# Independent per-group row maxima joined by a reduction on VectorE, and string-driven issue orders on ScalarE and TensorE

A Trainium2 kernel in raw Bass, reviewed for correctness before it was run.

## The reference

~~~python
import numpy as np
import jax
import jax.numpy as jnp
def _softmax(x, axis=-1):
    return jax.nn.softmax(x, axis=axis)
def _gelu(x):
    return jax.nn.gelu(x, approximate=True)
def _silu(x):
    return jax.nn.silu(x)
def _sigmoid(x):
    return jax.nn.sigmoid(x)
def _layernorm(x, axis=-1, eps=1e-5):
    m = jnp.mean(x, axis=axis, keepdims=True)
    v = jnp.var(x, axis=axis, keepdims=True)
    return (x - m) / jnp.sqrt(v + eps)
def _scatter_add(tgt, idx, src, axis=0):
    return tgt.at[idx].add(src)
def _segment_sum(src, seg, n):
    return jax.ops.segment_sum(src, seg, n)
kernel_name = 'mk_adj_resnorm_d1_adj_64_1c9e1d'
def setup_inputs(seed: int = 0):
    np.random.seed(seed)
    _w = jnp.asarray
    def _rec_inputs():
        import jax
        import jax.numpy as jnp
        _gk = jax.random.key(seed)
        x = -0.0001071 + 1.001 * jax.random.normal(jax.random.fold_in(_gk, 1), (8, 3000, 64), jnp.float32)
        _w = (1.0 + jnp.arange(3000, dtype=jnp.float32)) ** -0.5
        _w = _w / _w.mean()
        _pij = jnp.clip(0.00133333 * _w[:, None] * _w[None, :], 0.0, 1.0)
        _a = jax.random.uniform(jax.random.fold_in(_gk, 2), (8, 3000, 3000)) < _pij
        _af = _a.astype(jnp.float32)
        adj = _af
        return x, adj
    x, adj = _rec_inputs()
    def _L0_gnn_setup():
        import jax, jax.numpy as jnp
        import numpy as np
        B, N, F = (2, 3000, 64)
        H, OUT, ATT = (4, 16, 16)
        DENSITY = 0.01
        key = jax.random.key(seed)
        ks = jax.random.split(key, 6)
        h = jax.random.normal(ks[0], (B, N, F), dtype=jnp.float32)
        a = (jax.random.uniform(ks[1], (B, N, N)) < DENSITY).astype(jnp.float32)
        glorot = lambda k, shape: jax.random.uniform(k, shape, jnp.float32, -1.0, 1.0) * jnp.sqrt(6.0 / (shape[-2] + shape[-1]))
        kernel = glorot(ks[2], (H, F, OUT))
        attention_kernel = glorot(ks[3], (H, F, ATT))
        attention_kernel_2 = glorot(ks[4], (H, F, ATT))
        bias = jax.random.normal(ks[5], (1, 1, H, OUT), dtype=jnp.float32) * 0.01
        return {'h': h, 'a': a, 'kernel': kernel, 'attention_kernel': attention_kernel, 'attention_kernel_2': attention_kernel_2, 'bias': bias}
    _L0_gnn_all = _L0_gnn_setup()
    _L0_gnn_in = {k: v for k, v in _L0_gnn_all.items() if k in ('kernel', 'attention_kernel', 'attention_kernel_2', 'bias', )}
    del _L0_gnn_all
    return {
        "x": x,
        "adj": adj,
        "L0_gnn_kernel": _L0_gnn_in["kernel"],
        "L0_gnn_attention_kernel": _L0_gnn_in["attention_kernel"],
        "L0_gnn_attention_kernel_2": _L0_gnn_in["attention_kernel_2"],
        "L0_gnn_bias": _L0_gnn_in["bias"],
    }
def reference(x, adj, L0_gnn_kernel, L0_gnn_attention_kernel, L0_gnn_attention_kernel_2, L0_gnn_bias):
    import jax
    import jax.numpy as jnp
    def _L0_gnn_ref(h, a, kernel, attention_kernel, attention_kernel_2, bias):
        import jax, jax.numpy as jnp
        import numpy as np
        B, N, F = (2, 3000, 64)
        H, OUT, ATT = (4, 16, 16)
        DENSITY = 0.01
        feats = jnp.einsum('bnf,hfo->bhno', h, kernel)
        f_self = jnp.einsum('bnf,hfd->hbnd', h, attention_kernel)
        f_other = jnp.einsum('bnf,hfd->hbdn', h, attention_kernel_2)
        a_h = a[None]
        scores = jnp.einsum('hbnd,hbdm->hbnm', f_self, f_other)
        masked = a_h * scores
        masked = jnp.where(masked >= 0, masked, 0.2 * masked)
        masked = masked / jnp.sqrt(jnp.float32(ATT))
        masked = masked + jnp.where(a_h == 0, jnp.float32(-1000000000.0), jnp.float32(0.0))
        attn = jax.nn.softmax(masked, axis=-1)
        attn = attn * jnp.where(a_h == 0, jnp.float32(0.0), jnp.float32(1.0))
        attn = jnp.transpose(attn, (1, 0, 2, 3))
        node_features = jnp.einsum('bhnm,bhmo->bhno', attn, feats)
        node_features = node_features + jnp.transpose(bias, (0, 2, 1, 3))
        node_features = jax.nn.relu(node_features)
        node_features = jnp.transpose(node_features, (0, 2, 1, 3))
        return node_features.reshape(-1, N, H * OUT)
    x = _layernorm(x + _L0_gnn_ref(x, adj, L0_gnn_kernel, L0_gnn_attention_kernel, L0_gnn_attention_kernel_2, L0_gnn_bias), axis=-1)
    return x
_drawn_inputs = setup_inputs
def setup_inputs(seed=0):
    import zlib
    import numpy as np
    out = dict(_drawn_inputs(seed))
    spreads = {}
    factors = {'L0_gnn_bias': 8.0}
    for name, (base, spread) in spreads.items():
        noise = np.random.default_rng([zlib.crc32(name.encode()), seed]).standard_normal(out[name].shape)
        drawn = base * np.exp(spread * noise) if base else spread * noise
        out[name] = jnp.asarray(drawn.astype(out[name].dtype))
    for name, factor in factors.items():
        out[name] = (out[name] * factor).astype(out[name].dtype)
    return out
~~~

## The kernel before

This version passed the check below.

~~~python
import concourse.bass as bass
from concourse import mybir
from contextlib import ExitStack
B, N, F = 8, 3000, 64
HEADS, OUT, ATT = 4, 16, 16
ROWS = 125
TILES = N // ROWS
PAIRS = TILES // 2
ALL_TILES = B * TILES
UNITS = ALL_TILES * HEADS
SPAN = 500
GROUPS = N // (2 * SPAN)
BLOCKS = 4
STEPS = TILES // BLOCKS
LAG = 3
POOL_COLS = 1700
COPIES = 4
PENALTY = 3.0e37
FLOOR = -1.0e30
SLOPE = 0.2
EPS = 1e-5
Q_PART = (0, 1, 2, 0, 1, 2, 0, 1)
K_PART = (0, 0, 0, 1, 1, 1, 2, 2)
VW = 32
def gat_kernel(nc, x, adj, w_feat, w_self, w_other, bias, out):
    fp32, bf16 = mybir.dt.float32, mybir.dt.bfloat16
    ALU, ACT, AX = mybir.AluOpType, mybir.ActivationFunctionType, mybir.AxisListType
    x_rows = x.rearrange("b n f -> (b n) f")
    adj_rows = adj.rearrange("b n m -> (b n) m")
    out_rows = out.rearrange("b n f -> (b n) f")
    qk_dram = nc.dram_tensor("qk_parts", [B, 2, HEADS, 3, ATT, N], bf16, kind="Internal").ap()
    v_dram = nc.dram_tensor("values", [B, HEADS, ROWS, TILES * VW], fp32, kind="Internal").ap()
    qk_rows = qk_dram.rearrange("b s h t d n -> (b s h t d) n")
    HEAD_ROWS = 3 * ATT
    ctx = ExitStack()
    with ctx:
        def sb(name, shape, dt=fp32):
            return ctx.enter_context(nc.sbuf_tensor(name, shape, dt))
        def sem(name):
            return ctx.enter_context(nc.semaphore(name))
        ident = sb("ident", [128, 128])
        stack = sb("stack", [128, VW])
        w_qk = sb("w_qk", [F, 2 * HEADS * ATT])
        w_v = sb("w_v", [F, HEADS * OUT])
        bias_rows = sb("bias_rows", [ROWS, HEADS * OUT])
        minus_half = sb("minus_half", [ROWS, 1])
        parts = sb("parts", [128, 2, 3, N], bf16)
        v_prep = sb("v_prep", [ROWS, HEADS, TILES, VW])
        k_sb = sb("k_sb", [128, HEADS, N], bf16)
        v_sb = sb("v_sb", [ROWS, HEADS, TILES, VW])
        q_sb = sb("q_sb", [128, 2, HEADS, ROWS], bf16)
        pen = sb("pen", [ROWS, 2, N])
        probs = sb("probs", [128, HEADS, N])
        relu = sb("relu", [ROWS, 2, POOL_COLS])
        rest = probs[:, 0, :]
        xT_odd = sb("xT_odd", [F, N])
        xT = [probs[0:F, 1, :], xT_odd[:, :]]
        x_all = [probs[0:ROWS, 2 + c, 0:TILES * F].rearrange("p (t f) -> p t f", t=TILES) for c in range(2)]
        probsT = sb("probsT", [ROWS, COPIES, BLOCKS * ROWS])
        group_max = sb("group_max", [ROWS, HEADS, GROUPS])
        neg_max = sb("neg_max", [ROWS, HEADS])
        shift = sb("shift", [ROWS, HEADS])
        sums = sb("sums", [128, 2, HEADS, ROWS])
        x_in = sb("x_in", [ROWS, 2, F])
        den = sb("den", [ROWS, 2, HEADS])
        attended = sb("attended", [ROWS, 2, F])
        pre = sb("pre", [ROWS, F])
        pre2 = sb("pre2", [ROWS, 2, F])
        bn = sb("bn", [ROWS, 2, 6])
        moments = sb("moments", [ROWS, 2, 2])
        spread = sb("spread", [ROWS, 2, 2])
        y_out = sb("y_out", [ROWS, 2, F])
        bank = [ctx.enter_context(nc.psum_tensor(f"bank{i}", [128, 2 if i < 2 else 1, 512], fp32))
                for i in range(6)]
        scores_ps = [bank[0], bank[1]]
        transposed_ps = [bank[2], bank[3]]
        sums_ps = bank[4]
        final_ps = bank[5]
        const_loaded = sem("const_loaded")
        const_made = sem("const_made")
        stack_made = sem("stack_made")
        x_all_loaded = [sem(f"x_all_loaded{c}") for c in range(2)]
        prep_xT = sem("prep_xT")
        prep_xT_copied = sem("prep_xT_copied")
        prep_qk = sem("prep_qk")
        prep_first = sem("prep_first")
        prep_rest = sem("prep_rest")
        prep_second = sem("prep_second")
        prep_third = sem("prep_third")
        prep_v = sem("prep_v")
        prep_v_copied = sem("prep_v_copied")
        parts_stored = [sem(f"parts_stored{c}") for c in range(2)]
        values_stored = sem("values_stored")
        k_loaded = [sem(f"k_loaded{h}") for h in range(HEADS)]
        v_loaded = [sem(f"v_loaded{h}") for h in range(HEADS)]
        q_loaded = [sem(f"q_loaded{j}") for j in range(2)]
        adj_loaded = [sem(f"adj_loaded{j}") for j in range(2)]
        x_loaded = [sem(f"x_loaded{j}") for j in range(2)]
        out_stored = [sem(f"out_stored{j}") for j in range(2)]
        pen_ready = sem("pen_ready")
        scores_ready = sem("scores_ready")
        masked_ready = sem("masked_ready")
        dve_small = sem("dve_small")
        shift_ready = sem("shift_ready")
        leaky_ready = sem("leaky_ready")
        relu_ready = sem("relu_ready")
        added_ready = sem("added_ready")
        exp_ready = sem("exp_ready")
        transposed_ready = sem("transposed_ready")
        copied_ready = sem("copied_ready")
        weighted_done = sem("weighted_done")
        sums_copied = sem("sums_copied")
        final_ready = sem("final_ready")
        den_step = sem("den_step")
        attended_ready = sem("attended_ready")
        bn_ready = sem("bn_ready")
        moments_ready = sem("moments_ready")
        out_step = sem("out_step")
        block = ctx.enter_context(nc.Block())
        def all_pairs(engine, body):
            body(0, 0, True)
            with engine.Fori(1, PAIRS) as p:
                body(0, p, False)
            with engine.Fori(1, B) as b:
                with engine.Fori(0, PAIRS) as p:
                    body(b, p, False)
        POOL_STEPS = 6
        OUT_START = 4 * POOL_STEPS
        ATTENDED_START = 1
        def all_graphs(engine, body):
            for c in range(2):
                body(c, c, c == 0)
            with engine.Fori(1, B // 2) as q:
                for c in range(2):
                    body(2 * q + c, c, False)
        def group(g):
            return slice(2 * g * SPAN, 2 * (g + 1) * SPAN)
        def alone(engine, semaphore, value):
            engine.wait_ge(const_made, 5)
            engine.wait_ge(semaphore, value)
        @block.sync
        def _(sp):
            sp.dma_start(w_qk[:, 0:64].rearrange("f (h d) -> f h d", h=HEADS),
                         w_self.rearrange("h f d -> f h d")).then_inc(const_loaded, 16)
            sp.dma_start(w_qk[:, 64:128].rearrange("f (h d) -> f h d", h=HEADS),
                         w_other.rearrange("h f d -> f h d")).then_inc(const_loaded, 16)
            sp.dma_start(w_v[:, :].rearrange("f (h d) -> f h d", h=HEADS),
                         w_feat.rearrange("h f d -> f h d")).then_inc(const_loaded, 16)
            sp.dma_start(bias_rows[:, :],
                         bias.rearrange("a b h o -> (a b) (h o)").broadcast_to([ROWS, HEADS * OUT])
                         ).then_inc(const_loaded, 16)
            def load_graph(b, c, first):
                if not (isinstance(b, int) and b < 2):
                    sp.wait_ge(prep_xT, (b - 1) * STEPS)
                sp.dma_start(x_all[c], x_rows[bass.ds(b * N, N), :].rearrange("(t p) f -> p t f", p=ROWS)
                             ).then_inc(x_all_loaded[c], 16)
            def store_graph(b, c, first):
                for t, done in ((0, prep_first), (1, prep_second), (2, prep_third)):
                    sp.wait_ge(done, (b + 1) * STEPS)
                    for side in range(2):
                        sp.dma_start(qk_dram.rearrange("b s h t d n -> (b s) h t d n")
                                     [bass.ds(2 * b + side, 1), :, t, :, :].rearrange("a h d n -> (a h) d n"),
                                     parts[64 * side:64 * side + 64, c, t, :]).then_inc(parts_stored[c], 16)
                sp.wait_ge(prep_v_copied, (b + 1) * 3)
                sp.dma_start(v_dram.rearrange("b h p c -> (b h) p c")[bass.ds(b * HEADS, HEADS), :, :]
                             .rearrange("h p c -> p h c"),
                             v_prep[:, :, :, :].rearrange("p h t c -> p h (t c)")).then_inc(values_stored, 16)
            def load_adj(b, p, j, first):
                i = b * TILES + 2 * p + j
                if not first:
                    sp.wait_ge(masked_ready, (i - 1) * (HEADS * GROUPS))
                for lo, hi in ((0, 112), (112, ROWS)):
                    sp.dma_start(pen[lo:hi, j, :], adj_rows[bass.ds(i * ROWS + lo, hi - lo), :]
                                 ).then_inc(adj_loaded[j], 16)
            load_graph(0, 0, True)
            load_graph(1, 1, True)
            for j in range(2):
                load_adj(0, 0, j, True)
            store_graph(0, 0, True)
            load_graph(2, 0, False)
            store_graph(1, 1, False)
            load_graph(3, 1, False)
            with sp.Fori(1, B // 2 - 1) as q:
                for c in range(2):
                    store_graph(2 * q + c, c, False)
                    load_graph(2 * q + c + 2, c, False)
            store_graph(B - 2, 0, False)
            sp.wait_ge(parts_stored[0], B // 2 * 6 * 16)
            sp.wait_ge(values_stored, (B - 1) * 16)
            def load_q(b, p, j):
                for lo, rows in ((0, 3 * ATT), (3 * ATT, 3 * ATT), (6 * ATT, 2 * ATT)):
                    sp.dma_start(q_sb[lo:lo + rows, j, :, :],
                                 qk_rows[bass.ds(b * (2 * HEADS * HEAD_ROWS), HEADS * HEAD_ROWS),
                                         bass.ds((2 * p + j) * ROWS, ROWS)]
                                 .rearrange("(h r) n -> r h n", h=HEADS)[0:rows, :, :]
                                 ).then_inc(q_loaded[j], 16)
            def load_k(b, first):
                for h in range(HEADS):
                    if not first:
                        sp.wait_ge(scores_ready, b * (TILES * HEADS * GROUPS) - (HEADS - 1 - h) * GROUPS)
                    for g in range(8):
                        sp.dma_start(k_sb[g * ATT:(g + 1) * ATT, h, :],
                                     qk_rows[bass.ds(b * (2 * HEADS * HEAD_ROWS)
                                                     + ((HEADS + h) * 3 + K_PART[g]) * ATT, ATT), :]
                                     ).then_inc(k_loaded[h], 16)
            def load_v(b, first):
                for h in range(HEADS):
                    if not first:
                        sp.wait_ge(weighted_done, b * (TILES * HEADS * STEPS) - (HEADS - 1 - h) * STEPS)
                    sp.dma_start(v_sb[:, h, :, :].rearrange("p t c -> p (t c)"),
                                 v_dram.rearrange("b h p c -> (b h p) c")
                                 [bass.ds((b * HEADS + h) * ROWS, ROWS), :]).then_inc(v_loaded[h], 16)
            def load_first_pair(b, first):
                if not first:
                    load_adj(b, 0, 0, False)
                load_q(b, 0, 0)
                load_k(b, first)
                if not first:
                    load_adj(b, 0, 1, False)
                load_q(b, 0, 1)
                load_v(b, first)
            def load_pairs(b):
                with sp.Fori(1, PAIRS) as p:
                    for j in range(2):
                        load_adj(b, p, j, False)
                        load_q(b, p, j)
            load_first_pair(0, True)
            store_graph(B - 1, 1, False)
            sp.wait_ge(parts_stored[1], B // 2 * 6 * 16)
            sp.wait_ge(values_stored, B * 16)
            load_pairs(0)
            with sp.Fori(1, B) as b:
                load_first_pair(b, False)
                load_pairs(b)
        @block.gpsimd
        def _(pool):
            pool.memset(ident[:, :], 0.0).then_inc(const_made, 1)
            pool.memset(minus_half[:, :], -0.5).then_inc(const_made, 1)
            pool.memset(v_prep[:, :, :, :], 0.0).then_inc(const_made, 1)
            pool.wait_ge(const_made, 3)
            pool.memset(v_prep[:, :, :, OUT:OUT + 1], 1.0).then_inc(const_made, 1)
            pool.affine_select(out=ident[:, :], in_=ident[:, :], compare_op=ALU.not_equal, fill=1.0,
                               base=0, pattern=[[-1, 128]], channel_multiplier=1).then_inc(const_made, 1)
            pool.wait_ge(const_loaded, 64)
            pool.sem_inc(out_step, OUT_START)
            for j in range(2):
                pool.dma_start(x_in[:, j, :], x_rows[j * ROWS:(j + 1) * ROWS, :]).then_inc(x_loaded[j], 16)
            def penalty(i, j, rounds):
                alone(pool, adj_loaded[j], rounds * 32)
                pool.tensor_scalar(pen[:, j, :], pen[:, j, :], -1.0, PENALTY, ALU.add, ALU.mult
                                   ).then_inc(pen_ready, 1)
            def add_relu(v, h):
                pool.wait_ge(relu_ready, v + 1)
                pool.tensor_tensor(probs[0:ROWS, h, 0:POOL_COLS], probs[0:ROWS, h, 0:POOL_COLS],
                                   relu[:, h % 2, :], ALU.add).then_inc(added_ready, 1)
            def residual(i, j, rounds, more):
                base = OUT_START + i * POOL_STEPS
                pool.wait_ge(attended_ready, i + 1 + ATTENDED_START)
                pool.wait_ge(out_step, base)
                pool.tensor_tensor(pre[:, :], attended[:, j, :], bias_rows[:, :], ALU.add).then_inc(out_step, 1)
                alone(pool, out_step, base + 1)
                pool.tensor_scalar(pre[:, :], pre[:, :], 0.0, None, ALU.max).then_inc(out_step, 1)
                pool.wait_ge(out_step, base + 2)
                pool.wait_ge(x_loaded[j], rounds * 16)
                pool.tensor_tensor(pre2[:, j, :], pre[:, :], x_in[:, j, :], ALU.add).then_inc(out_step, 1)
                pool.wait_ge(out_step, base + 3)
                if more:
                    pool.dma_start(x_in[:, j, :], x_rows[bass.ds((i + 2) * ROWS, ROWS), :]
                                   ).then_inc(x_loaded[j], 16)
            def normalised(i, j, rounds, first):
                base = OUT_START + i * POOL_STEPS
                alone(pool, moments_ready, i + 1)
                pool.tensor_scalar(spread[:, j, 0:1], moments[:, j, 1:2], EPS, None, ALU.add
                                   ).then_inc(out_step, 1)
                pool.wait_ge(out_step, base + 4)
                pool.tensor_tensor(spread[:, j, 1:2], spread[:, j, 0:1], minus_half[:, :], ALU.pow
                                   ).then_inc(out_step, 1)
                alone(pool, out_step, base + 5)
                if not first:
                    alone(pool, out_stored[j], (rounds - 1) * 16)
                pool.tensor_scalar(y_out[:, j, :], pre2[:, j, :], moments[:, j, 0:1], spread[:, j, 1:2],
                                   ALU.subtract, ALU.mult).then_inc(out_step, 1)
                pool.wait_ge(out_step, base + 6)
                pool.dma_start(out_rows[bass.ds(i * ROWS, ROWS), :], y_out[:, j, :]
                               ).then_inc(out_stored[j], 16)
            penalty(0, 0, 1)
            def pair(p, begin, end):
                for j in range(2):
                    i = 2 * p + j
                    for h in range(HEADS):
                        if not (begin and i == 0 and h == 0):
                            add_relu(i * HEADS + h - 1, (h - 1) % HEADS)
                        if h == 0 and not (begin and i < 3):
                            normalised(i - 3, 1 - j, p - 1 + j, begin and i < 5)
                        if h == 1 and not (end and j == 1):
                            penalty(i + 1, 1 - j, p + 1 + j)
                        if h == 2 and not (begin and i < 2):
                            residual(i - 2, j, p, True)
            pair(0, True, False)
            pair(1, True, False)
            pair(2, True, False)
            with pool.Fori(3, ALL_TILES // 2 - 1) as p:
                pair(p, False, False)
            pair(ALL_TILES // 2 - 1, False, True)
            add_relu(UNITS - 1, HEADS - 1)
            normalised(ALL_TILES - 3, 1, ALL_TILES // 2 - 1, False)
            for j in range(2):
                residual(ALL_TILES - 2 + j, j, ALL_TILES // 2, False)
                normalised(ALL_TILES - 2 + j, j, ALL_TILES // 2, False)
            for j in range(2):
                pool.wait_ge(out_stored[j], ALL_TILES // 2 * 16)
        @block.scalar
        def _(act):
            def project_graph(b, c, first):
                for s in range(STEPS):
                    act.wait_ge(prep_xT, b * STEPS + s + 1)
                    if s == 0 and not (isinstance(b, int) and b < 2):
                        act.wait_ge(prep_v, (b - 1) * 3)
                        act.wait_ge(prep_qk, (b - 1) * STEPS)
                    act.activation(xT[c][:, s * SPAN:(s + 1) * SPAN], bank[2 + s % 2][0:F, 0, 0:SPAN],
                                   ACT.Copy).then_inc(prep_xT_copied, 1)
                if not (isinstance(b, int) and b < 2):
                    act.wait_ge(parts_stored[c], (b - c) * (3 * 16))
                for s in range(STEPS + 1):
                    if s < STEPS:
                        act.wait_ge(prep_qk, b * STEPS + s + 1)
                        act.activation(parts[:, c, 0, s * SPAN:(s + 1) * SPAN],
                                       bank[s % 2][:, (s // 2) % 2, 0:SPAN], ACT.Copy).then_inc(prep_first, 1)
                    if s > 0:
                        act.wait_ge(prep_rest, b * STEPS + s)
                        act.activation(parts[:, c, 1, (s - 1) * SPAN:s * SPAN],
                                       rest[:, (s - 1) * SPAN:s * SPAN], ACT.Copy).then_inc(prep_second, 1)
            all_graphs(act, project_graph)
            def copy_step(v, hv, s):
                n = v * STEPS + s
                act.wait_ge(transposed_ready, n + 1)
                if not (isinstance(n, int) and n < COPIES):
                    act.wait_ge(weighted_done, n - COPIES + 1)
                act.activation(probsT[:, (2 * hv + s) % COPIES, :],
                               transposed_ps[s % 2][0:ROWS, 0, 0:BLOCKS * ROWS],
                               ACT.Copy).then_inc(copied_ready, 1)
            def exps(v, h, g):
                if g == 0:
                    act.wait_ge(shift_ready, v + 1)
                    act.wait_ge(leaky_ready, v + 1)
                    act.wait_ge(added_ready, v + 1)
                act.activation(probs[0:ROWS, h, group(g)], probs[0:ROWS, h, group(g)], ACT.Exp,
                               bias=shift[:, h:h + 1], scale=SLOPE / ATT ** 0.5).then_inc(exp_ready, 1)
            def copy_sums(v, h, i, j, wait):
                act.wait_ge(weighted_done, (v + 1) * STEPS)
                if wait:
                    act.wait_ge(final_ready, i - 1)
                act.activation(sums[:, 1 - j, h, :], sums_ps[:, 0, 0:ROWS], ACT.Copy).then_inc(sums_copied, 1)
            def position(u, i, j, h, wait, begin, end):
                n = u if begin else LAG + 2
                for g in range(GROUPS):
                    if n >= LAG and end < LAG:
                        copy_step(u - LAG, (h - LAG) % HEADS, 2 * g)
                    if g == 0 and n >= LAG + 1:
                        copy_sums(u - LAG - 1, h, i, j, wait)
                    if n >= LAG - 1 and end < LAG - 1:
                        exps(u - LAG + 1, (h - LAG + 1) % HEADS, g)
                    if n >= LAG and end < LAG:
                        copy_step(u - LAG, (h - LAG) % HEADS, 2 * g + 1)
            def pair(b, p, first):
                for j in range(2):
                    i = b * TILES + 2 * p + j
                    for h in range(HEADS):
                        position(i * HEADS + h, i, j, h, not first, first, -1)
            all_pairs(act, pair)
            for n in range(LAG + 1):
                position(UNITS + n, ALL_TILES, 0, n, True, False, n)
        @block.vector
        def _(dve):
            dve.wait_ge(const_made, 5)
            for g in range(4):
                dve.tensor_copy(stack[32 * g:32 * g + 32, :], ident[32 * g:32 * g + 32, 32 * g:32 * g + 32]
                                ).then_inc(stack_made, 1)
            def project_graph(b, c, first):
                for s in range(STEPS + 1):
                    if s < STEPS:
                        cols = slice(s * SPAN, (s + 1) * SPAN)
                        dve.wait_ge(prep_first, b * STEPS + s + 1)
                        dve.tensor_tensor(rest[:, cols], bank[s % 2][:, (s // 2) % 2, 0:SPAN],
                                          parts[:, c, 0, cols], ALU.subtract).then_inc(prep_rest, 1)
                    if s > 0:
                        cols = slice((s - 1) * SPAN, s * SPAN)
                        dve.wait_ge(prep_second, b * STEPS + s)
                        dve.tensor_tensor(parts[:, c, 2, cols], rest[:, cols], parts[:, c, 1, cols],
                                          ALU.subtract).then_inc(prep_third, 1)
                if not first:
                    dve.wait_ge(values_stored, b * 16)
                for s in range(3):
                    dve.wait_ge(prep_v, b * 3 + s + 1)
                    dve.tensor_copy(
                        v_prep[:, :, 8 * s:8 * s + 8, 0:OUT],
                        bank[4 + s % 2][0:ROWS, 0, :].rearrange("p (t h o) -> p h t o", t=8, h=HEADS)
                    ).then_inc(prep_v_copied, 1)
            all_graphs(dve, project_graph)
            dve.sem_inc(attended_ready, ATTENDED_START)
            def masked(u, i, j, h, g, start):
                if g == 0 and h == 0:
                    dve.wait_ge(pen_ready, i + 1)
                if not start:
                    dve.wait_ge(transposed_ready, (u - HEADS) * STEPS + 2 * g + 2)
                if g > 0:
                    alone(dve, masked_ready, u * GROUPS + g)
                alone(dve, scores_ready, u * GROUPS + g + 1)
                dve.tensor_tensor_reduce(
                    out=probs[0:ROWS, h, group(g)].rearrange("p (a c) -> p a c", a=2),
                    in0=scores_ps[(h * GROUPS + g) % 2][0:ROWS, :, 0:SPAN],
                    in1=pen[:, j, group(g)].rearrange("p (a c) -> p a c", a=2),
                    scale=1.0, scalar=FLOOR if g == 0 else group_max[:, h, g - 1:g], op0=ALU.add, op1=ALU.max,
                    accum_out=group_max[:, h, g:g + 1]).then_inc(masked_ready, 1)
            def leaky(h, lo, hi):
                return dve.scalar_tensor_tensor(
                    out=probs[0:ROWS, h, lo:hi], in0=probs[0:ROWS, h, lo:hi], scalar=1.0 / SLOPE,
                    in1=probs[0:ROWS, h, lo:hi], op0=ALU.mult, op1=ALU.max)
            def last_leaky(v, h):
                dve.wait_ge(masked_ready, (v + 1) * GROUPS)
                leaky(h, POOL_COLS, N).then_inc(leaky_ready, 1)
                dve.tensor_scalar(neg_max[:, h:h + 1], group_max[:, h, GROUPS - 1:GROUPS], -1.0 / ATT ** 0.5, None,
                                  ALU.mult).then_inc(dve_small, 1)
            def row_shift(v, h, start):
                dve.wait_ge(dve_small, v + 1)
                if not start:
                    dve.wait_ge(exp_ready, (v - HEADS + 1) * GROUPS)
                dve.scalar_tensor_tensor(out=shift[:, h:h + 1], in0=neg_max[:, h:h + 1], scalar=SLOPE,
                                         in1=neg_max[:, h:h + 1], op0=ALU.mult, op1=ALU.min
                                         ).then_inc(shift_ready, 1)
            def unit(u, i, j, h, start):
                before = not (start and h == 0)
                v, hv = u - 1, (h - 1) % HEADS
                masked(u, i, j, h, 0, start)
                if before:
                    last_leaky(v, hv)
                masked(u, i, j, h, 1, start)
                if before:
                    row_shift(v, hv, isinstance(v, int) and v < HEADS)
                masked(u, i, j, h, 2, start)
                if not (isinstance(u, int) and u < 2):
                    dve.wait_ge(added_ready, u - 1)
                dve.wait_ge(masked_ready, u * GROUPS + 2)
                dve.tensor_scalar(relu[:, h % 2, :], probs[0:ROWS, h, 0:POOL_COLS], 0.0,
                                  1.0 / SLOPE - 1.0, ALU.max, ALU.mult).then_inc(relu_ready, 1)
            def normalise(i, j, first):
                dve.wait_ge(final_ready, i + 2)
                if not first:
                    dve.wait_ge(out_step, OUT_START + (i - 2) * POOL_STEPS + 1)
                dve.tensor_scalar(den[:, j, :], final_ps[0:ROWS, 0, 0:HEADS * VW]
                                  .rearrange("p (h c) -> p h c", h=HEADS)[:, :, OUT], 1e-30, None, ALU.max
                                  ).then_inc(den_step, 1)
                dve.wait_ge(den_step, 2 * i + 1)
                dve.reciprocal(den[:, j, :], den[:, j, :]).then_inc(den_step, 1)
                dve.wait_ge(den_step, 2 * i + 2)
                dve.tensor_tensor(
                    attended[:, j, :].rearrange("p (h o) -> p h o", h=HEADS),
                    final_ps[0:ROWS, 0, 0:HEADS * VW].rearrange("p (h c) -> p h c", h=HEADS)[:, :, 0:OUT],
                    den[:, j, :].unsqueeze(2).broadcast_to([ROWS, HEADS, OUT]), ALU.mult
                ).then_inc(attended_ready, 1)
            def statistics(i, j):
                dve.wait_ge(out_step, OUT_START + i * POOL_STEPS + 3)
                dve.bn_stats(bn[:, j, :], pre2[:, j, :]).then_inc(bn_ready, 1)
                alone(dve, bn_ready, i + 1)
                dve.bn_aggr(moments[:, j, :], bn[:, j, :]).then_inc(moments_ready, 1)
            def pair(b, p, first):
                for j in range(2):
                    i = b * TILES + 2 * p + j
                    for h in range(HEADS):
                        unit(i * HEADS + h, i, j, h, first and j == 0)
                        if h == 0 and not first:
                            normalise(i - 2, j, False)
                        if h == HEADS - 1 and not first:
                            statistics(i - 2, j)
            all_pairs(dve, pair)
            last_leaky(UNITS - 1, HEADS - 1)
            row_shift(UNITS - 1, HEADS - 1, False)
            for j in range(2):
                normalise(ALL_TILES - 2 + j, j, False)
                statistics(ALL_TILES - 2 + j, j)
        @block.tensor
        def _(pe):
            pe.wait_ge(const_made, 5)
            pe.wait_ge(const_loaded, 64)
            def project_graph(b, c, first):
                alone(pe, x_all_loaded[c], (b - c) * 8 + 16)
                for s in range(STEPS):
                    if not (first and s < 2):
                        alone(pe, prep_xT_copied, b * STEPS + s - 1)
                    for t in range(BLOCKS):
                        last = pe.transpose(bank[2 + s % 2][0:F, 0, t * ROWS:(t + 1) * ROWS],
                                            x_all[c][:, s * BLOCKS + t, :], ident[0:ROWS, 0:ROWS])
                    last.then_inc(prep_xT, 1)
                for s in range(STEPS):
                    pe.wait_ge(prep_xT_copied, b * STEPS + s + 1)
                    if not (first and s < 4):
                        pe.wait_ge(prep_rest, b * STEPS + s - 3)
                        pe.wait_ge(prep_first, b * STEPS + s - 3)
                    pe.matmul(bank[s % 2][:, (s // 2) % 2, 0:SPAN], w_qk[:, :],
                              xT[c][:, s * SPAN:(s + 1) * SPAN], start=True, stop=True).then_inc(prep_qk, 1)
                for s in range(3):
                    if not (first and s < 2):
                        pe.wait_ge(prep_v_copied, b * 3 + s - 1)
                    for t in range(8):
                        last = pe.matmul(bank[4 + s % 2][0:ROWS, 0, t * 64:(t + 1) * 64],
                                         xT[c][:, (8 * s + t) * ROWS:(8 * s + t + 1) * ROWS], w_v[:, :],
                                         start=True, stop=True)
                    last.then_inc(prep_v, 1)
            all_graphs(pe, project_graph)
            pe.wait_ge(prep_v_copied, B * 3)
            pe.wait_ge(prep_rest, B * STEPS)
            pe.wait_ge(stack_made, 4)
            pe.sem_inc(final_ready, 1)
            def scores(u, j, h, g, b, start):
                n = u * GROUPS + g
                if g == 0:
                    pe.wait_ge(k_loaded[h], (b + 1) * (8 * 16))
                if not (start and n < 2):
                    pe.wait_ge(masked_ready, n - 1)
                for c in range(2):
                    lo = (2 * g + c) * SPAN
                    last = pe.matmul(scores_ps[(h * GROUPS + g) % 2][0:ROWS, c, 0:SPAN],
                                     q_sb[:, j, h, :], k_sb[:, h, lo:lo + SPAN], start=True, stop=True)
                last.then_inc(scores_ready, 1)
            def transposes(v, h, s):
                n = v * STEPS + s
                if s % 2 == 0:
                    pe.wait_ge(exp_ready, v * GROUPS + s // 2 + 1)
                if not (isinstance(n, int) and n < 2):
                    pe.wait_ge(copied_ready, n - 1)
                for c in range(BLOCKS):
                    m = (s * BLOCKS + c) * ROWS
                    last = pe.transpose(transposed_ps[s % 2][0:ROWS, 0, c * ROWS:(c + 1) * ROWS],
                                        probs[0:ROWS, h, m:m + ROWS], ident[0:ROWS, 0:ROWS])
                last.then_inc(transposed_ready, 1)
            def weighted(v, h, s, b):
                n = v * STEPS + s
                if s == 0:
                    if b is not None:
                        pe.wait_ge(v_loaded[h], (b + 1) * 16)
                    if not (isinstance(v, int) and v < 1):
                        pe.wait_ge(sums_copied, v)
                pe.wait_ge(copied_ready, n + 1)
                buf = (2 * h + s) % COPIES
                for c in range(BLOCKS):
                    last = pe.matmul(sums_ps[32 * c:32 * c + VW, 0, 0:ROWS], v_sb[:, h, s * BLOCKS + c, :],
                                     probsT[:, buf, c * ROWS:(c + 1) * ROWS],
                                     start=(s == 0), stop=(s == STEPS - 1), tile_position=(0, 32 * c))
                last.then_inc(weighted_done, 1)
            def final(i, j, first):
                pe.wait_ge(sums_copied, (i + 1) * HEADS)
                if not first:
                    pe.wait_ge(attended_ready, i + ATTENDED_START)
                for h in range(HEADS):
                    last = pe.matmul(final_ps[0:ROWS, 0, h * VW:(h + 1) * VW], sums[:, j, h, :], stack[:, :],
                                     start=True, stop=True)
                last.then_inc(final_ready, 1)
            def lagged(v, h, k, b, before):
                transposes(v, h, k)
                if k > 0:
                    weighted(v, h, k - 1, b)
                elif before:
                    weighted(v - 1, (h - 1) % HEADS, STEPS - 1, b)
            def pair(b, p, first):
                for j in range(2):
                    i = b * TILES + 2 * p + j
                    start = first and j == 0
                    pe.wait_ge(q_loaded[j], (b * PAIRS + p + 1) * (3 * 16))
                    for h in range(HEADS):
                        u = i * HEADS + h
                        for g in range(GROUPS):
                            lag = not (start and h < LAG)
                            bb = b if h >= LAG or j == 1 else None
                            v, hv = u - LAG, (h - LAG) % HEADS
                            for what in "TSVUW":
                                if what == "S":
                                    scores(u, j, h, g, b, start and h == 0)
                                    if h == 0 and g == 0 and not first:
                                        final(i - 2, j, False)
                                elif not lag:
                                    continue
                                elif what == "T":
                                    transposes(v, hv, 2 * g)
                                elif what == "U":
                                    transposes(v, hv, 2 * g + 1)
                                elif what == "V":
                                    if g > 0:
                                        weighted(v, hv, 2 * g - 1, bb)
                                    elif not (start and h == LAG):
                                        weighted(v - 1, (hv - 1) % HEADS, STEPS - 1, bb)
                                elif what == "W":
                                    weighted(v, hv, 2 * g, bb)
            all_pairs(pe, pair)
            final(ALL_TILES - 2, 0, False)
            for v in range(UNITS - LAG, UNITS):
                for k in range(STEPS):
                    lagged(v, v % HEADS, k, None, True)
            weighted(UNITS - 1, HEADS - 1, STEPS - 1, None)
            final(ALL_TILES - 1, 1, False)
_INS = ["x", "adj", "L0_gnn_kernel", "L0_gnn_attention_kernel", "L0_gnn_attention_kernel_2", "L0_gnn_bias"]
def kernel(**inputs):
    import numpy as _np
    import concourse.bacc as _bacc
    from concourse import mybir as _mybir
    from concourse.bass_utils import run_bass_kernel_spmd as _run
    nc = _bacc.Bacc("TRN2", target_bir_lowering=False, num_devices=1)
    arrays, args = {}, []
    for name in _INS:
        a = _np.ascontiguousarray(inputs[name])
        arrays[f"in_{name}"] = a
        args.append(nc.dram_tensor(f"in_{name}", a.shape, _mybir.dt.from_np(a.dtype), kind="ExternalInput").ap())
    out = nc.dram_tensor("out_0", (B, N, F), _mybir.dt.from_np(_np.dtype("float32")), kind="ExternalOutput").ap()
    gat_kernel(nc, *args, out)
    r = _run(nc, [arrays], core_ids=[0])
    return r.results[0]["out_0"]
~~~

## The change

Each masked score group now reduces to its own maximum from the constant `FLOOR`, so the three groups of a row no longer wait for one another. A `reduce_max` over the three results then gives the row maximum, and the scaled negative moves into `row_shift`. The exponentials get their own count `EXPS`, and the interleaving of ScalarE and TensorE work is written as `ORDER` strings so that it can be tuned.

~~~diff
--- before.py
+++ after.py
@@ -11,8 +11,9 @@
 SPAN = 500
 GROUPS = N // (2 * SPAN)
 BLOCKS = 4
 STEPS = TILES // BLOCKS
+EXPS = 3
 LAG = 3
 POOL_COLS = 1700
 COPIES = 4
 PENALTY = 3.0e37
@@ -57,8 +58,9 @@
         xT = [probs[0:F, 1, :], xT_odd[:, :]]
         x_all = [probs[0:ROWS, 2 + c, 0:TILES * F].rearrange("p (t f) -> p t f", t=TILES) for c in range(2)]
         probsT = sb("probsT", [ROWS, COPIES, BLOCKS * ROWS])
         group_max = sb("group_max", [ROWS, HEADS, GROUPS])
+        row_max = sb("row_max", [ROWS, HEADS])
         neg_max = sb("neg_max", [ROWS, HEADS])
         shift = sb("shift", [ROWS, HEADS])
         sums = sb("sums", [128, 2, HEADS, ROWS])
         x_in = sb("x_in", [ROWS, 2, F])
@@ -339,30 +341,36 @@
                 act.activation(probsT[:, (2 * hv + s) % COPIES, :],
                                transposed_ps[s % 2][0:ROWS, 0, 0:BLOCKS * ROWS],
                                ACT.Copy).then_inc(copied_ready, 1)
             def exps(v, h, g):
+                cols = slice(g * (N // EXPS), (g + 1) * (N // EXPS))
                 if g == 0:
                     act.wait_ge(shift_ready, v + 1)
                     act.wait_ge(leaky_ready, v + 1)
                     act.wait_ge(added_ready, v + 1)
-                act.activation(probs[0:ROWS, h, group(g)], probs[0:ROWS, h, group(g)], ACT.Exp,
+                act.activation(probs[0:ROWS, h, cols], probs[0:ROWS, h, cols], ACT.Exp,
                                bias=shift[:, h:h + 1], scale=SLOPE / ATT ** 0.5).then_inc(exp_ready, 1)
             def copy_sums(v, h, i, j, wait):
                 act.wait_ge(weighted_done, (v + 1) * STEPS)
                 if wait:
                     act.wait_ge(final_ready, i - 1)
                 act.activation(sums[:, 1 - j, h, :], sums_ps[:, 0, 0:ROWS], ACT.Copy).then_inc(sums_copied, 1)
+            ORDER = "CSECCECCEC"
             def position(u, i, j, h, wait, begin, end):
                 n = u if begin else LAG + 2
-                for g in range(GROUPS):
-                    if n >= LAG and end < LAG:
-                        copy_step(u - LAG, (h - LAG) % HEADS, 2 * g)
-                    if g == 0 and n >= LAG + 1:
-                        copy_sums(u - LAG - 1, h, i, j, wait)
-                    if n >= LAG - 1 and end < LAG - 1:
-                        exps(u - LAG + 1, (h - LAG + 1) % HEADS, g)
-                    if n >= LAG and end < LAG:
-                        copy_step(u - LAG, (h - LAG) % HEADS, 2 * g + 1)
+                e = c = 0
+                for what in ORDER:
+                    if what == "C":
+                        if n >= LAG and end < LAG:
+                            copy_step(u - LAG, (h - LAG) % HEADS, c)
+                        c += 1
+                    elif what == "S":
+                        if n >= LAG + 1:
+                            copy_sums(u - LAG - 1, h, i, j, wait)
+                    else:
+                        if n >= LAG - 1 and end < LAG - 1:
+                            exps(u - LAG + 1, (h - LAG + 1) % HEADS, e)
+                        e += 1
             def pair(b, p, first):
                 for j in range(2):
                     i = b * TILES + 2 * p + j
                     for h in range(HEADS):
@@ -402,30 +410,30 @@
                 if g == 0 and h == 0:
                     dve.wait_ge(pen_ready, i + 1)
                 if not start:
                     dve.wait_ge(transposed_ready, (u - HEADS) * STEPS + 2 * g + 2)
-                if g > 0:
-                    alone(dve, masked_ready, u * GROUPS + g)
                 alone(dve, scores_ready, u * GROUPS + g + 1)
                 dve.tensor_tensor_reduce(
                     out=probs[0:ROWS, h, group(g)].rearrange("p (a c) -> p a c", a=2),
                     in0=scores_ps[(h * GROUPS + g) % 2][0:ROWS, :, 0:SPAN],
                     in1=pen[:, j, group(g)].rearrange("p (a c) -> p a c", a=2),
-                    scale=1.0, scalar=FLOOR if g == 0 else group_max[:, h, g - 1:g], op0=ALU.add, op1=ALU.max,
+                    scale=1.0, scalar=FLOOR, op0=ALU.add, op1=ALU.max,
                     accum_out=group_max[:, h, g:g + 1]).then_inc(masked_ready, 1)
             def leaky(h, lo, hi):
                 return dve.scalar_tensor_tensor(
                     out=probs[0:ROWS, h, lo:hi], in0=probs[0:ROWS, h, lo:hi], scalar=1.0 / SLOPE,
                     in1=probs[0:ROWS, h, lo:hi], op0=ALU.mult, op1=ALU.max)
             def last_leaky(v, h):
                 dve.wait_ge(masked_ready, (v + 1) * GROUPS)
                 leaky(h, POOL_COLS, N).then_inc(leaky_ready, 1)
-                dve.tensor_scalar(neg_max[:, h:h + 1], group_max[:, h, GROUPS - 1:GROUPS], -1.0 / ATT ** 0.5, None,
+                dve.reduce_max(row_max[:, h:h + 1], group_max[:, h, :], AX.X).then_inc(dve_small, 1)
+            def row_shift(v, h, start):
+                dve.wait_ge(dve_small, 2 * v + 1)
+                dve.tensor_scalar(neg_max[:, h:h + 1], row_max[:, h:h + 1], -1.0 / ATT ** 0.5, None,
                                   ALU.mult).then_inc(dve_small, 1)
-            def row_shift(v, h, start):
-                dve.wait_ge(dve_small, v + 1)
+                dve.wait_ge(dve_small, 2 * v + 2)
                 if not start:
-                    dve.wait_ge(exp_ready, (v - HEADS + 1) * GROUPS)
+                    dve.wait_ge(exp_ready, (v - HEADS + 1) * EXPS)
                 dve.scalar_tensor_tensor(out=shift[:, h:h + 1], in0=neg_max[:, h:h + 1], scalar=SLOPE,
                                          in1=neg_max[:, h:h + 1], op0=ALU.mult, op1=ALU.min
                                          ).then_inc(shift_ready, 1)
             def unit(u, i, j, h, start):
@@ -523,10 +531,10 @@
                                      q_sb[:, j, h, :], k_sb[:, h, lo:lo + SPAN], start=True, stop=True)
                 last.then_inc(scores_ready, 1)
             def transposes(v, h, s):
                 n = v * STEPS + s
-                if s % 2 == 0:
-                    pe.wait_ge(exp_ready, v * GROUPS + s // 2 + 1)
+                if s * EXPS % STEPS == 0:
+                    pe.wait_ge(exp_ready, v * EXPS + s * EXPS // STEPS + 1)
                 if not (isinstance(n, int) and n < 2):
                     pe.wait_ge(copied_ready, n - 1)
                 for c in range(BLOCKS):
                     m = (s * BLOCKS + c) * ROWS
@@ -554,48 +562,49 @@
                 for h in range(HEADS):
                     last = pe.matmul(final_ps[0:ROWS, 0, h * VW:(h + 1) * VW], sums[:, j, h, :], stack[:, :],
                                      start=True, stop=True)
                 last.then_inc(final_ready, 1)
-            def lagged(v, h, k, b, before):
-                transposes(v, h, k)
-                if k > 0:
-                    weighted(v, h, k - 1, b)
-                elif before:
-                    weighted(v - 1, (h - 1) % HEADS, STEPS - 1, b)
+            ORDER = "TSWTWTSWTWTSWTW"
+            def interleaved(u, tile, j, h, b, b_values, start, finals):
+                v, hv = u - LAG, (h - LAG) % HEADS
+                lagged = not (start and h < LAG)
+                g = t = 0
+                w = -1
+                for what in ORDER:
+                    if what == "S":
+                        scores(u, j, h, g, b, start and h == 0)
+                        if h == 0 and g == 0 and finals:
+                            final(tile - 2, j, False)
+                        g += 1
+                    elif what == "T":
+                        if lagged:
+                            transposes(v, hv, t)
+                        t += 1
+                    else:
+                        if lagged and w >= 0:
+                            weighted(v, hv, w, b_values)
+                        elif lagged and not (start and h == LAG):
+                            weighted(v - 1, (hv - 1) % HEADS, STEPS - 1, b_values)
+                        w += 1
+            def trailing(v, h):
+                for s in range(STEPS):
+                    transposes(v, h, s)
+                    if s > 0:
+                        weighted(v, h, s - 1, None)
+                    else:
+                        weighted(v - 1, (h - 1) % HEADS, STEPS - 1, None)
             def pair(b, p, first):
                 for j in range(2):
                     i = b * TILES + 2 * p + j
                     start = first and j == 0
                     pe.wait_ge(q_loaded[j], (b * PAIRS + p + 1) * (3 * 16))
                     for h in range(HEADS):
                         u = i * HEADS + h
-                        for g in range(GROUPS):
-                            lag = not (start and h < LAG)
-                            bb = b if h >= LAG or j == 1 else None
-                            v, hv = u - LAG, (h - LAG) % HEADS
-                            for what in "TSVUW":
-                                if what == "S":
-                                    scores(u, j, h, g, b, start and h == 0)
-                                    if h == 0 and g == 0 and not first:
-                                        final(i - 2, j, False)
-                                elif not lag:
-                                    continue
-                                elif what == "T":
-                                    transposes(v, hv, 2 * g)
-                                elif what == "U":
-                                    transposes(v, hv, 2 * g + 1)
-                                elif what == "V":
-                                    if g > 0:
-                                        weighted(v, hv, 2 * g - 1, bb)
-                                    elif not (start and h == LAG):
-                                        weighted(v - 1, (hv - 1) % HEADS, STEPS - 1, bb)
-                                elif what == "W":
-                                    weighted(v, hv, 2 * g, bb)
+                        interleaved(u, i, j, h, b, b if h >= LAG or j == 1 else None, start, not first)
             all_pairs(pe, pair)
             final(ALL_TILES - 2, 0, False)
             for v in range(UNITS - LAG, UNITS):
-                for k in range(STEPS):
-                    lagged(v, v % HEADS, k, None, True)
+                trailing(v, v % HEADS)
             weighted(UNITS - 1, HEADS - 1, STEPS - 1, None)
             final(ALL_TILES - 1, 1, False)
 _INS = ["x", "adj", "L0_gnn_kernel", "L0_gnn_attention_kernel", "L0_gnn_attention_kernel_2", "L0_gnn_bias"]
 def kernel(**inputs):
~~~

## The check

The check is the build for the chip, then a run in the instruction-level simulator with its race detector on. The run must end, and the outputs must be finite and agree with the reference within bounds. The ways it can end:

A. it passes
B. a data race: two accesses to the same memory (SBUF, PSUM or DRAM) that nothing orders, a PSUM bank conflict among them
C. a semaphore race: a wait that different increments can meet, or an increment or clear that is not ordered with a wait and can change what the wait sees
D. deadlock or hang: instructions wait on each other for ever, whether the build finds the cycle, the simulator stops, or the run times out
E. NaN or inf turns up in an output or on the way
F. wrong values: finite, but they differ from the reference by more than the check allows
G. a read of memory that was never written or still holds another tile's data, or an access out of bounds
H. the build refuses the kernel: no space, an operand or instruction that the hardware rules do not allow, or a check of the builder such as low-precision accumulation
I. the chip stops the program with an error

## The review, before the run

**Maximum chain (VectorE), the only change of dataflow.** The old code read `group_max[:, h, g - 1:g]` as the starting scalar, so it needed the `masked_ready` self-wait for g > 0. Now `scalar=FLOOR` is an immediate for every g, and nothing in `masked` reads `group_max`.
- Each group writes its own column, so the three writes are disjoint.
- The wait sequence left for g > 0 (transposed, then `alone` on `scores_ready`) is the one g = 0 already used.

**What the removed wait might also have ordered.**
- The relu step reads columns 0..1699, which are groups 0 and 1. It still has `dve.wait_ge(masked_ready, u * GROUPS + 2)`.
- `last_leaky` still waits for `(v + 1) * GROUPS`, so `leaky` and `reduce_max` see all three groups.
- The rewrite of `probs` four units later still waits for `(u - HEADS) * STEPS + 2 * g + 2`, which covers the transposes of exactly those columns.
- TensorE refills a scores bank only after `masked_ready >= n - 1`, so masked n-2 is done. The parity `(h * GROUPS + g) % 2` equals n % 2, because a tile has 12 groups.
- SP reloads `pen` on `(i - 1) * 12`, unchanged. No reader leaned on the removed wait.

**`row_max`, `neg_max`, `shift`.**
- `reduce_max` of unit v brings `dve_small` to 2v+1, and `tensor_scalar` brings it to 2v+2. Both waits name those values.
- In `unit`, `last_leaky(v)` and `row_shift(v)` both run before the next unit's `last_leaky`, so the two increments stay paired. The final unit makes both calls after the loop, for a total of 1536.
- All increments come from VectorE, and each is waited for before the next.
- `group_max` and `row_max` are rewritten four units later. By then VectorE has waited for 2v+1 and 2v+2, so both reads have finished.
- `neg_max` is rewritten after a transposed wait that implies the exponentials of unit v-4, hence its `shift_ready`.
- `shift` is protected by `(v - HEADS + 1) * EXPS`, the count after unit v-4.

**Exponentials.** `N // EXPS` is 1000, so `cols` equals the old `group(g)`. In `transposes`, `s * EXPS % STEPS == 0` holds for s = 0, 2, 4. The waits are then 3v+1, 3v+2 and 3v+3, as before. Step s reads columns 500s to 500s+499, inside exponential s//2.

**ScalarE order.** The old loop unrolls to C0 S E0 C1, C2 E1 C3, C4 E2 C5, which is `CSECCECCEC`. The `begin` and `end` guards carry over, and the counters advance even when a step is skipped.

**TensorE order.** `TSVUW` over three groups gives T0 S0 W(-1) T1 W0, T2 S1 W1 T3 W2, T4 S2 W3 T5 W4. The new string has those 15 letters in that order.
- w starts at -1, and that slot issues the previous unit's last step, skipped for `start and h == LAG`.
- `final` still follows the first S when `finals` is true.
- The `b_values` argument is the old `bb`, and `trailing` repeats the old tail order.
- Every wait meets the same increments, so no new cycle can form.

**Space, shapes, values.** `row_max` adds 16 bytes per partition to roughly 200 KB, below the usable size of about 208 KiB that the Trainium skill's "SBUF — State Buffer" page gives. The reduction is [125, 3] to [125, 1] along the free dimension, all fp32. Every column is written before it is read. The maximum of three maxima, each floored at -1e30, equals the chained maximum exactly. Rows without neighbours still give -1e30.

**Least trusted place.** `dve.reduce_max(row_max[:, h:h + 1], group_max[:, h, :], AX.X)` is an operation this kernel had not used, with the axis passed by position. The new `2 * v + 1` waits also add a register expression. The same expression form already appears in `bass.ds(2 * b + side, 1)`, and the argument order agrees with the usual out, in, axis.

A 92%, B 2.5%, C 1%, D 1%, E 0.5%, F 1%, G 0.5%, H 1%, I 0.5%.

Forecast: A

## The result

The version passed the check.

## Which parts matter

Each of these was run through the same check:

- the change without its part at lines 354 to 407 (from `def position(u, i, j, h, wait, begin, end):`) of the kernel before: passed the check
- the change without its part at lines 413 to 427 (from `scale=1.0, scalar=FLOOR if g == 0 else group_max[:, h, g - 1:g], op0=A`) of the kernel before: failed with a data race ("RaceCondition: Single-core race (core 0) / READ(group_max) without proper synchronization with prior op WRITE(group_max) which is DVE instruction #125, but this READ is only synchronized with DVE instructions through #124. / Prior Instruction I-2536 : DVE TENSOR_TENSOR_REDUCE_ADD_MAX wait:S[scores_ready]>=1 out=[dt.float32@probs_set:[[12000, 125], [1, 1000]], dt.float32@group_max_set:[[12, 125], [1, 1]]] in=[dt.float32@bank0_set:[[1024, 125], [512, 2], [1, 500]], dt.float32@pen_set:[[6000, 125], [1, 1000]], -1000000000000000000000000000000, 1] isa_opcode")

## Why

**Group maxima.** For g > 0 the old reduction started group g from `group_max[:, h, g - 1:g]`, which the VectorE reduction of group g - 1 had written. The lines `if g > 0:` and `alone(dve, masked_ready, u * GROUPS + g)` ordered that read after that write. The change removes those lines and also makes the start value `scalar=FLOOR`, so `masked` no longer reads `group_max`. The three groups of a unit write separate columns.

The partial runs and the run of the whole change bear on this point. With the part at lines 413 to 427 left out, the chained scalar stays while the wait, at lines 406 and 407, is gone. That version failed with "READ(group_max) without proper synchronization with prior op WRITE(group_max)".

The reported write waits for `S[scores_ready]>=1`. Since the wait value is `u * GROUPS + g + 1`, this is unit 0, group 0. In that mixed version the value so written is read by group 1 of the same unit alone, because the old `last_leaky` reads column `GROUPS - 1`.

With the part at lines 354 to 407 left out, the wait stays beside the constant start (and the old ScalarE loop stays), and the check passed. The whole change, which drops the wait, passed as well, so with the chain gone the check does not need the wait.

**Join of the maxima.** `reduce_max` reads all three columns, and `last_leaky` first executes `dve.wait_ge(masked_ready, (v + 1) * GROUPS)`, so all three writes have completed. Two waits order the short chain that follows:
- `reduce_max` raises `dve_small` to 2v+1, and `dve.wait_ge(dve_small, 2 * v + 1)` stands before the read of `row_max`.
- `tensor_scalar` raises it to 2v+2, and `dve.wait_ge(dve_small, 2 * v + 2)` stands before the read of `neg_max`.

Over 768 units this gives 1536 increments, all from VectorE and in order. Had the first wait stayed at `v + 1`, it would be met too early for v > 0, because earlier units already supply that count. The read of `row_max` would then be unordered (not run).

**Reuse after four units.** VectorE has passed the 2v+1 wait, so the read of `group_max` is finished before those columns are written again. `shift` is guarded by `dve.wait_ge(exp_ready, (v - HEADS + 1) * EXPS)`, which counts every exponential through unit v-4.

**Relu and leaky.** Relu reads columns 0 to 1699, which lie in groups 0 and 1, and keeps `dve.wait_ge(masked_ready, u * GROUPS + 2)`. The removed wait was not the only cover for that read.

**Orders and counts.** The old ScalarE loop unrolls to `CSECCECCEC`, and the old TensorE loop to the 15 letters of `TSWTWTSWTWTSWTW`. With `EXPS = 3`, `N // EXPS` is 1000, and `s * EXPS % STEPS == 0` holds at s = 0, 2 and 4. Those waits name 3v+1, 3v+2 and 3v+3, as before. A string with fewer E letters than `EXPS` would leave `exp_ready` short of the count that TensorE waits for (not run).

**Values.** The maximum of three maxima, each floored at -1e30, equals the chained maximum.

**Not settled.** No partial run isolates the TensorE rewrite; its safety rests on the unrolling above and on the pass of the whole change. No other `EXPS` or order string was run, and nothing shown measures speed.

## On a chip

No run on a chip is shown. The Trainium skill's page "VectorE: DVE Perf Modes" reports that, on trn2, a `[P,1]` statistic used as the next VectorE instruction's scalar with no semaphore between was read stale, and that the flush after a VectorE instruction does not make a same-engine read of its result safe. The waits on `dve_small` are therefore not to be dropped for a chip, although `row_max` and `neg_max` are read here as tensor inputs, not as the scalar operand of that measurement. Timing and the numerics of the real engines are left open; nothing shown covers them.

## The review in hindsight

The forecast was right. The deciding step was "Now `scalar=FLOOR` is an immediate for every g, and nothing in `masked` reads `group_max`". It linked the removed wait to the removed read, and the partial run that kept the read but not the wait confirmed the link with a race on `group_max`.

The review then asked what else the removed wait might have ordered, and closed relu, `last_leaky`, the bank refill and the reuse of `probs` by a line each. Unrolling both order strings against the old loops closed the question of issue order.

It named `reduce_max` as the least trusted place because the operation was new to the kernel. No partial run tests that operation alone; it ran without fault in the whole change. The runs do show that the removed wait depends on the new start value, and the review had treated that first and correctly.

## What to carry to other kernels

When a change removes a wait between two instructions of one engine, find every access the wait ordered, reads and later rewrites alike, and check that each is gone or still ordered by something else. The partial run that kept the chained scalar read without its wait failed with a race, although both instructions sit on VectorE. When a semaphore gains a second increment per trip, rewrite every wait on it with the new count. When a loop becomes an order string, unroll both and compare them letter by letter.
